# A change to a kernel

A Trainium2 kernel in Tile for eight cores. Each change is traced through the code before it is run; then its result is given, and at the end why.

## The inputs

From the reference program:

~~~python
kernel_name = 'mk_conv_attn_hybrid_d2_conv_nchw128_r2_43427f'
~~~

The reference program's inputs, by name, type and shape, before any split over the cores:

~~~text
x: bfloat16 [16, 64, 32, 32]
L0_conv_w_i2s: bfloat16 [128, 64]
L0_conv_w_left: bfloat16 [128, 32, 2]
L0_conv_b_left: bfloat16 [128]
L0_conv_w_right: bfloat16 [128, 32, 2]
L0_conv_b_right: bfloat16 [128]
L0_conv_w_skip: bfloat16 [64, 32]
L0_conv_b_skip: bfloat16 [64]
L1_attn_W_in: bfloat16 [64, 256]
L1_attn_W_delta: bfloat16 [128, 128]
L1_attn_W_B: bfloat16 [128, 128]
L1_attn_W_C: bfloat16 [128, 128]
L1_attn_W_out: bfloat16 [128, 64]
L1_attn_A: bfloat16 [128, 128]
L1_attn_D: bfloat16 [128]
L1_ffn_gate_w: bfloat16 [32, 64]
L1_ffn_gate_b: bfloat16 [32]
L1_ffn_weight1: bfloat16 [32, 65, 256]
L1_ffn_weight2: bfloat16 [32, 257, 64]
~~~

## The kernel

This version passes the check below. Parts that the changes do not touch are left out, as marked.

~~~python
from concourse import bass, mybir, masks
BF = mybir.dt.bfloat16
F32 = mybir.dt.float32
AF = mybir.ActivationFunctionType
OP = mybir.AluOpType
ENG = mybir.EngineType
_STOP = None
def input_shard_spec():
    return {"x": (("core_a", "core_b", "hbm"), None, None, None)}
def _lstm_weights(nc, ins, w, lw):
    t = {}
    t["wl"] = lw.tile([128, 32, 2], BF, name="wl")
    t["wr"] = lw.tile([128, 32, 2], BF, name="wr")
    t["wi"] = lw.tile([128, 64], BF, name="wi")
    t["ws"] = lw.tile([64, 32], BF, name="ws")
    t["brow"] = lw.tile([1, 4, 128], BF, name="brow")
    t["bsk16"] = lw.tile([128, 1], BF, name="bsk16")
    nc.sync.dma_start(out=t["wl"][:], in_=ins["L0_conv_w_left"][:, :, :])
    nc.scalar.dma_start(out=t["wr"][:], in_=ins["L0_conv_w_right"][:, :, :])
    nc.sync.dma_start(out=w["xT"][:], in_=ins["x"][:, :, :, :].rearrange("b c h w -> (b c) (h w)"))
    nc.scalar.dma_start(out=t["wi"][:], in_=ins["L0_conv_w_i2s"][:, :])
    for s in range(4):
# ... lines 23 to 29 left out
def _load_rest(nc, ins, w, sb, lw, ud):
    win = []
    for b in range(2):
        t = sb.tile([128, 256], BF, name=f"win{b}")
# ... lines 34 to 36 left out
    wcat = sb.tile([128, 3, 128], BF, name="wcat")
    nc.sync.dma_start(out=wcat[:, 0, :], in_=ins["L1_attn_W_B"][:, :])
    nc.sync.dma_start(out=wcat[:, 1, :], in_=ins["L1_attn_W_delta"][:, :])
    wc = sb.tile([128, 128], BF, name="wc")
    nc.sync.dma_start(out=wc[:], in_=ins["L1_attn_W_C"][:, :])
    A = sb.tile([128, 128], BF, name="A")
    nc.sync.dma_start(out=A[:], in_=ins["L1_attn_A"][:, :])
    gw = sb.tile([32, 64], BF, name="gw")
    nc.sync.dma_start(out=gw[:], in_=ins["L1_ffn_gate_w"][:, :])
    gb16 = sb.tile([64, 1], BF, name="gb16")
# ... lines 47 to 51 left out
    w2b = sb.tile([16, 2, 64], BF, name="w2b")
    nc.sync.dma_start(out=w2b[:], in_=ins["L1_ffn_weight2"][:, 256:257, :].rearrange("(p e) h o -> p e (h o)", e=2))
    bm = sb.tile([32, 2], BF, name="bm")
# ... lines 55 to 57 left out
    me16 = sb.tile([128, 64], BF, name="me16")
# ... lines 59 to 63 left out
    zero = lw.tile([128, 1056], BF, name="zero")
# ... lines 65 to 69 left out
    mean_w = sb.tile([128, 128], F32, name="mean_w")
# ... lines 71 to 73 left out
    mean16 = sb.tile([128, 128], BF, name="mean16")
    nc.gpsimd.tensor_copy(out=mean16[:], in_=mean_w[:])
    eps = sb.tile([128, 1], F32, name="eps")
    nc.gpsimd.memset(eps[:], 1e-5)
    nc.gpsimd.tensor_copy(out=wcat[:, 2, :], in_=w["ident"][:])
    mask = sb.tile([128, 32], BF, name="mask")
    for q in range(4):
        nc.gpsimd.tensor_copy(out=mask[q * 32:q * 32 + 32, :], in_=w["ident"][q * 32:q * 32 + 32, q * 32:q * 32 + 32])
    adg = sb.tile([128, 32, 128], BF, name="adg")
    nc.gpsimd.tensor_mul(adg[:], A[:].unsqueeze(1).to_broadcast([128, 32, 128]), mask[:].unsqueeze(2).to_broadcast([128, 32, 128]))
    onesq = sb.tile([128, 128], BF, name="onesq")
    nc.gpsimd.memset(onesq[:], 1.0)
    kqj = "p (q k j) -> p k q j"
    wz = []
    for b in range(2):
        t = sb.tile([128, 128], BF, name=f"wz{b}")
        nc.gpsimd.tensor_scalar(out=t[:].rearrange("p (k q j) -> p k q j", k=4, q=4), in0=win[b][:, 128:256].rearrange(kqj, k=4, q=4), scalar1=0.5, scalar2=None, op0=OP.mult)
        wz.append(t)
    gb = sb.tile([64, 1], F32, name="gb")
    nc.gpsimd.tensor_copy(out=gb[:], in_=gb16[:])
    gcat = sb.tile([32, 2, 64], BF, name="gcat")
    for b in range(2):
        nc.gpsimd.tensor_copy(out=gcat[:, b, :], in_=gw[:])
    gqs = [[sb.tile([128, 4, 128], BF, name=f"gq{i}{t}") for t in range(2)] for i in range(2)]
    mds = [sb.tile([128, 768], BF, name=f"md{i}") for i in range(3)]
    for t in gqs[0] + gqs[1] + mds:
        nc.gpsimd.memset(t[:], 0.0)
    w.update(bm=bm, me16=me16, mask=mask, mean16=mean16, win=win, wcat=wcat, wc=wc, mean=mean_w, eps=eps, adg=adg, onesq=onesq, wz=wz, gb=gb, gcat=gcat, w2b=w2b, gqs=gqs, mds=mds)
def _lstm(nc, tc, ins, w, sb, lw, lt, x1):
    xT = w["xT"]
    wl, wr, wi, ws, brow = lt["wl"], lt["wr"], lt["wi"], lt["ws"], lt["brow"]
    wt = [lw.tile([128, 4, 128], BF, name=f"wt{t}") for t in range(2)]
    whL = lw.tile([128, 4, 128], BF, name="whL")
    whR = lw.tile([128, 4, 128], BF, name="whR")
    skL = lw.tile([128, 128], BF, name="skL")
    skR = lw.tile([128, 128], BF, name="skR")
    dl = [lw.tile([128, 33, 34], BF, name=f"dl{i}") for i in range(2)]
    hb = [lw.tile([128, 33, 32], BF, name=f"hb{i}") for i in range(2)]
# ... lines 112 to 117 left out
    cat = lw.tile([128, 3, 128], BF, name="cat")
    cats = lw.tile([64, 4, 32], BF, name="cats")
    xm = lw.tile([128, 32, 32], BF, name="xm")
# ... lines 121 to 127 left out
    with tc.psum_pool(name="lp0", bufs=1) as lp0:
        p = lp0.tile([128, 128], BF, name="tph")
# ... lines 130 to 135 left out
        for tap in range(2):
            p = lp0.tile([128, 128], BF, name=f"tp{tap}")
            nc.tensor.transpose(p[:], cat[:, tap, :], w["ident"][:])
            for s in range(4):
                r = slice(s * 32, s * 32 + 32)
                nc.scalar.copy(wt[tap][r, :, r], p[r, :].rearrange("p (q f) -> p q f", q=4))
    cst = lw.tile([128, 32, 32], BF, name="cst")
    with tc.psum_pool(name="lp", bufs=1) as lp, tc.sbuf_pool(name="ls", bufs=3) as ls:
        pre = [lp.tile([128, 4, 256], F32, name=f"pre{k}") for k in range(4)]
        with tc.manual_schedule(engines={ENG.PE}):
            for k in range(4):
                cs = slice(k * 256, k * 256 + 256)
                for q in range(4):
                    nc.tensor.matmul(pre[k][:, q, :], whL[:, q, :], xT[:, cs], start=(q % 2 == 0), stop=True, skip_group_check=True)
                    nc.tensor.matmul(pre[k][:, q, :], whR[:, q, :], xm[:].rearrange("p h w -> p (h w)")[:, cs], start=False, stop=True, skip_group_check=True)
                for q in range(4):
                    nc.tensor.matmul(pre[k][:, q, :], brow[0:1, q, :], w["ones"][:, 0:256], start=False, stop=True, skip_group_check=True)
        for t in range(32):
            cur, prv = t % 2, (t + 1) % 2
            for k in range(4):
                rs = slice(k * 8, k * 8 + 8)
                rs1 = slice(k * 8 + 1, k * 8 + 9)
                sg = ls.tile([128, 4, 8, 32], BF, name="sg")
                nc.scalar.activation(sg[:].rearrange("p q h w -> p (q h w)"), pre[k][:].rearrange("p q n -> p (q n)"), AF.Sigmoid)
                cc = cst[:, rs, :]
                if t == 0:
                    nc.vector.tensor_mul(cc, sg[:, 2], sg[:, 3])
                else:
                    ig = ls.tile([128, 8, 32], BF, name="ig")
                    nc.vector.tensor_mul(ig[:], sg[:, 2], sg[:, 3])
                    nc.vector.tensor_mul(cc, cc, sg[:, 1])
                    nc.vector.tensor_add(cc, cc, ig[:])
                th = ls.tile([128, 8, 32], BF, name="th")
                nc.scalar.activation(th[:], cc, AF.Tanh)
                hn = hb[cur][:, rs1, :]
                nc.vector.tensor_mul(hn, sg[:, 0], th[:])
                if t < 31:
                    nc.vector.tensor_sub(dl[cur][:, rs1, 2:34], hn, hb[prv][:, rs1, :])
            for k in range(4):
                if t < 31:
                    for q in range(4):
                        o = pre[k][:, q, :].rearrange("p (h w) -> p h w", h=8)
                        nc.tensor.matmul(o, wt[0][:, q, :], dl[cur][:, k * 8:k * 8 + 8, 1:33], start=False, stop=True, skip_group_check=True)
                        nc.tensor.matmul(o, wt[1][:, q, :], dl[cur][:, k * 8 + 1:k * 8 + 9, 1:33], start=False, stop=True, skip_group_check=True)
            if t == 0:
                _load_rest(nc, ins, w, sb, lw, w["ud"])
                nc.gpsimd.tensor_copy(out=cats[:], in_=ws[:].unsqueeze(1).to_broadcast([64, 4, 32]))
                bsk = lw.tile([128, 1], F32, name="bsk")
                nc.gpsimd.tensor_copy(out=bsk[:], in_=lt["bsk16"][:])
                won = sb.tile([128, 64], BF, name="won")
                nc.sync.dma_start(out=won[:], in_=ins["L1_attn_W_out"][:, :])
                perm = sb.tile([128, 128], BF, name="perm")
                nc.gpsimd.tensor_copy(out=perm[:].rearrange("p (k q j) -> p k q j", k=4, q=4), in_=w["ident"][:].rearrange("p (q k j) -> p k q j", k=4, q=4))
                wo = sb.tile([128, 2, 128], BF, name="wo")
                nc.gpsimd.memset(wo[:], 0.0)
                gT = sb.tile([128, 64], F32, name="gT")
                nc.gpsimd.memset(gT[:], 0.0)
                w2bT = sb.tile([128, 16], F32, name="w2bT")
                woc = sb.tile([128, 2, 128], BF, name="woc")
                nc.gpsimd.memset(woc[:], 0.0)
                w.update(perm=perm, wo=wo, woc=woc, gT=gT, w2bT=w2bT)
    hf = hb[1]
    hrev = lw.tile([128, 32, 32], BF, name="hrev")
    with tc.psum_pool(name="lp2", bufs=1) as lp2:
        nc.scalar.activation(w["warm"][:], w["eps"][0:1, :], AF.Ln)
        p = lp2.tile([128, 64], BF, name="tps")
        nc.tensor.transpose(p[:], cats[:].rearrange("p s f -> p (s f)"), w["ident"][0:64, 0:64])
        for s in range(4):
            r = slice(s * 32, s * 32 + 32)
            c0 = (s % 2) * 64
            nc.scalar.copy((skL if s < 2 else skR)[r, c0:c0 + 64], p[r, :])
        for c in range(2):
            nc.vector.tensor_copy(out=hrev[:, c * 16:c * 16 + 16], in_=hf[:, c * 16:c * 16 + 16, ::-1])
            p = lp2.tile([128, 512], F32, name=f"sk{c}")
# ... lines 210 to 213 left out
        pw = lp2.tile([128, 64], F32, name="pw")
        nc.tensor.matmul(pw[:], w["perm"][:], won[:], start=True, stop=True)
        for b in range(2):
            nc.scalar.copy(w["wo"][:, b, b * 64:b * 64 + 64], pw[:])
        wm = lw.tile([128, 1], F32, name="wm")
        nc.vector.tensor_reduce(out=wm[:], in_=pw[:], axis=mybir.AxisListType.X, op=OP.add)
        nc.vector.tensor_scalar(out=wm[:], in0=wm[:], scalar1=-1.0 / 64, scalar2=None, op0=OP.mult)
        for b in range(2):
            nc.scalar.activation(w["woc"][:, b, b * 64:b * 64 + 64], pw[:], AF.Identity, bias=wm[:])
        p = lp2.tile([128, 32], BF, name="pgt")
        nc.tensor.transpose(p[:], w["gcat"][:].rearrange("p b c -> p (b c)"), w["ident"][0:32, 0:32])
        for b in range(2):
            nc.scalar.copy(w["gT"][b * 64:b * 64 + 64, :].rearrange("p (e b l) -> p e b l", e=2, b=2)[:, :, b, :], p[b * 64:b * 64 + 64, :].rearrange("p (l e) -> p e l", e=2))
        p = lp2.tile([128, 16], BF, name="pwb")
        nc.tensor.transpose(p[:], w["w2b"][:].rearrange("p e o -> p (e o)"), w["ident"][0:16, 0:16])
        nc.scalar.copy(w["w2bT"][:], p[:])
def _ssm(nc, tc, ins, w, x1, xn, finish):
    ud, wcat, wc, adg, perm, wo, mds, gqs = (w[n] for n in ("ud", "wcat", "wc", "adg", "perm", "wo", "mds", "gqs"))
    with tc.sbuf_pool(name="sw", bufs=1) as sw:
        xs = sw.tile([128, 2, 8, 2, 64], BF, name="xs")
        zs = sw.tile([128, 2, 2, 512], BF, name="zs")
        d3 = sw.tile([128, 3, 2, 512], BF, name="d3")
        CT = sw.tile([128, 2, 2, 512], BF, name="CT")
        D1 = sw.tile([128, 2, 2, 512], BF, name="D1")
        nc.gpsimd.memset(D1[:], 0.0)
        def front(lp, m0, m1, xs_pool_op):
            n = (m1 - m0) * 64
            cs = slice(m0 * 128, m1 * 128)
            ms = slice(m0, m1)
            hs = slice(m0 * 64, m1 * 64)
            pf = lp()
            for b in range(2):
                nc.tensor.matmul(pf[b][:, 0:2 * n], w["win"][b][:, 0:128], xn[:, cs], start=True, stop=True, skip_group_check=True)
                v = pf[b][:, 0:2 * n].rearrange("p (m l t) -> p t m l", m=m1 - m0, t=2)
                if b:
                    nc.vector.tensor_copy(out=xs[:, :, ms, b, :], in_=v)
                else:
                    nc.scalar.copy(xs[:, :, ms, b, :], v)
            pf = lp()
            for b in range(2):
                for t in range(2):
                    nc.tensor.matmul(pf[b][:, t * n:t * n + n], wcat[:, 1, :], xs[:, t, ms, b, :], start=True, stop=True, skip_group_check=True)
                v = pf[b][:, 0:2 * n].rearrange("p (t l) -> p t l", t=2)
                if b:
                    nc.vector.tensor_copy(out=d3[:, 0:2, b, hs], in_=v)
                else:
                    nc.scalar.copy(d3[:, 0:2, b, hs], v)
                xs_pool_op.tensor_add(d3[:, 2, b, hs], d3[:, 0, b, hs], d3[:, 1, b, hs])
        with tc.psum_pool(name="lnp", bufs=1) as lp, tc.psum_pool(name="sp0", bufs=2) as sp0, tc.sbuf_pool(name="sz", bufs=1) as sz:
            ce = sz.tile([128, 1024], F32, name="ce")
            sq = sz.tile([128, 1024], BF, name="sq")
            rs = sz.tile([128, 1024], F32, name="rs")
            pv = lp.tile([128, 1024], F32, name="pv")
            pm = lp.tile([128, 1024], F32, name="pm")
# ... lines 268 to 275 left out
            nc.scalar.activation(rs[:], rs[:], AF.Exp, scale=-0.5)
            nc.vector.tensor_mul(xn[:, 0:128], ce[:, 0:128], rs[:, 0:128])
            nc.vector.tensor_mul(xn[:, 128:512], ce[:, 128:512], rs[:, 128:512])
            nc.gpsimd.tensor_mul(xn[:, 512:1024], ce[:, 512:1024], rs[:, 512:1024])
            nc.sync.dma_start(out=w["ced"][:, :], in_=ce[:])
            def lpa():
                return [sp0.tile([128, 512], F32, name=f"pf{b}") for b in range(2)]
            front(lpa, 0, 1, nc.vector)
            front(lpa, 1, 4, nc.gpsimd)
        with tc.sbuf_pool(name="sA", bufs=6, reuse_waits="tile") as sA, tc.sbuf_pool(name="sB", bufs=5, reuse_waits="tile") as sB, \
             tc.sbuf_pool(name="sc", bufs=2, reuse_waits="tile") as sc, tc.sbuf_pool(name="sd", bufs=1, reuse_waits="tile") as sd, \
             tc.psum_pool(name="pa", bufs=2, reuse_waits="tile") as pa, tc.psum_pool(name="pb", bufs=3, reuse_waits="tile") as pb, \
             tc.psum_pool(name="py", bufs=1, reuse_waits="tile") as py:
            side, sideD = {}, {}
            def at(d, i, f):
                d.setdefault(i, []).append(f)
            def back(c, b, i0):
                cs = slice(c * 512, c * 512 + 512)
                ms = slice(c * 4, c * 4 + 4)
                hs = slice(c * 256, c * 256 + 256)
                h = {}
                def s0():
                    pg = pa.tile([128, 2, 256], F32, name="pg")
                    for t in range(2):
                        nc.tensor.matmul(pg[:, t], wc[:], xs[:, t, ms, b, :], start=True, stop=True, skip_group_check=True)
                    nc.scalar.copy(CT[:, b, :, hs], pg[:])
                def s1():
                    h["z"] = pa.tile([128, 512], F32, name="pg")
                    nc.tensor.matmul(h["z"][:], w["wz"][b][:], xn[:, cs], start=True, stop=True)
                    h["sg"] = sd.tile([128, 512], BF, name="sg")
                    nc.scalar.activation(h["sg"][:], h["z"][:], AF.Tanh)
                def s2():
                    v = "p (l t) -> p t l"
                    nc.vector.scalar_tensor_tensor(out=zs[:, b, :, hs], in0=h["sg"][:].rearrange(v, t=2), scalar=1.0, in1=h["z"][:].rearrange(v, t=2), op0=OP.add, op1=OP.mult)
                def s3():
                    h["p5"] = pa.tile([128, 4, 64], F32, name="pg")
                    nc.tensor.matmul(h["p5"][:], wcat[:, 0, :], xs[:, 0, ms, b, :], start=True, stop=True)
                def s4():
                    G = sd.tile([128, 4, 64], BF, name="G")
                    nc.vector.tensor_mul(G[:], xs[:, 0, ms, b, :], h["p5"][:])
                    h["CG"] = sd.tile([128, 256], BF, name="CG")
                    nc.gpsimd.tensor_mul(h["CG"][:], G[:].rearrange("p m l -> p (m l)"), CT[:, b, 0, hs])
                def s5():
                    h["p6"] = pa.tile([128, 256], F32, name="pg")
                    nc.tensor.matmul(h["p6"][:], w["onesq"][:], h["CG"][:], start=True, stop=True)
                def s6():
                    nc.vector.tensor_mul(D1[:, b, 0, hs], d3[:, 0, b, hs], h["p6"][:])
                at(side, i0, s0)
                at(side, i0 + 1, s1)
                at(sideD, i0 + 1, s2)
                at(side, i0 + 2, s3)
                at(sideD, i0 + 2, s4)
                at(side, i0 + 5, s5)
                at(sideD, i0 + 5, s6)
            def front2(i0):
                h = {}
                ms, hs = slice(4, 8), slice(256, 512)
                def f0(b):
                    pg = pa.tile([128, 512], F32, name="pg")
                    nc.tensor.matmul(pg[:], w["win"][b][:, 0:128], xn[:, 512:1024], start=True, stop=True)
                    nc.scalar.copy(xs[:, :, ms, b, :], pg[:].rearrange("p (m l t) -> p t m l", m=4, t=2))
                def f1(b):
                    pg = pa.tile([128, 2, 256], F32, name="pg")
                    for t in range(2):
                        nc.tensor.matmul(pg[:, t], wcat[:, 1, :], xs[:, t, ms, b, :], start=True, stop=True, skip_group_check=True)
                    nc.scalar.copy(d3[:, 0:2, b, hs], pg[:])
                    nc.gpsimd.tensor_add(d3[:, 2, b, hs], d3[:, 0, b, hs], d3[:, 1, b, hs])
                for b in range(2):
                    at(side, i0 + 2 * b, lambda b=b: f0(b))
                    at(side, i0 + 4 + 2 * b, lambda b=b: f1(b))
            back(0, 0, 1)
            back(0, 1, 7)
            front2(18)
            back(1, 0, 34)
            back(1, 1, 42)
            toks, Ss, P1s, yps = {}, {}, {}, {}
            aas, a12s, injs, pxs, b1s, m1s = {}, {}, {}, {}, {}, {}
            build = []
            def tok(m):
                res = []
                pt = pa.tile([128, 2, 512], F32, name="pg")
                for t in range(2):
                    nc.tensor.matmul(pt[:, t, 0:384], xs[:, t, m].rearrange("p b l -> p (b l)"), wcat[:].rearrange("p a n -> p (a n)"), start=True, stop=True, skip_group_check=True)
                tk = sc.tile([128, 2, 384], BF, name="tk")
                nc.scalar.copy(tk[:], pt[:, :, 0:384])
                for t in range(2):
                    U = sc.tile([128, 32, 128], BF, name=f"U{t}")
                    Gq = gqs[m % 2][t]
                    res.append((Gq, U))
                    if m:
                        db = ud[m % 2][t]
                        nc.sync.dma_start(out=db[:, :].rearrange("q (j s) -> q j s", j=32)[:, :, 0:128], in_=tk[:, t, 128:256])
                        for q in range(4):
                            nc.sync.dma_start(out=U[q * 32:q * 32 + 32], in_=db[q:q + 1, 0:131072].rearrange("a (j l d) -> (a j) l d", j=32, l=32))
                    for q in (0, 2, 1, 3):
                        r = slice(q * 32, q * 32 + 32)
                        eng = nc.gpsimd if m or q % 2 else nc.vector
                        eng.tensor_mul(Gq[r, q, :], tk[r, t, 0:128], tk[r, t, 256:384])
                def ubuild(k):
                    for t in range(2):
                        eng = nc.gpsimd if k else nc.vector
                        uv = res[t][1][:].rearrange("p l (q k j) -> p k l q j", q=4, k=4)[:, k]
                        dv = tk[:, t, 128:256].rearrange("p (q k j) -> p k q j", q=4, k=4)[:, k]
                        eng.tensor_mul(uv, dv.unsqueeze(1).to_broadcast([128, 32, 4, 8]), w["mask"][:].unsqueeze(2).unsqueeze(3).to_broadcast([128, 32, 4, 8]))
                if m == 0:
                    build.append(ubuild)
                toks[m] = res
            yorder = [(b, t, l) for t in (1, 0) for b in range(2) for l in range(32)]
            yq = []
            def ymm(wu, idx):
                b, t, l = yorder[idx]
                src = (P1s if t == 0 else Ss)[wu][:, b, :, l]
                nc.tensor.matmul(yps[wu][:, b, t, l:l + 1], src, CT[:, b, t, wu * 32 + l:wu * 32 + l + 1], start=False, stop=True, skip_group_check=True)
            def ynext():
                if yq:
                    ymm(*yq.pop(0))
            def yinit(wu):
                yp = py.tile([128, 2, 2, 32], F32, name="yp")
                yps[wu] = yp
                nc.tensor.matmul(yp[:], perm[:], D1[:, :, :, wu * 32:wu * 32 + 32], start=True, stop=True, skip_group_check=True)
            def yfin(wu):
                zv = zs[:, :, :, wu * 32:wu * 32 + 32]
                nc.vector.tensor_mul(zv, zv, yps[wu][:])
            def mdset(wu):
                cp = (lambda o, i: nc.vector.tensor_copy(out=o, in_=i)) if wu == 0 else (lambda o, i: nc.sync.dma_start(out=o, in_=i))
                md = mds[wu % 3]
                ps = slice(wu * 32, wu * 32 + 32)
                for q in range(4):
                    r = slice(q * 32, q * 32 + 32)
                    cp(md[r, q * 128:q * 128 + 128].rearrange("p (t b l) -> p t b l", t=2, b=2), d3[r, 0:2, :, ps])
                    o = md[r, 512 + (q // 2) * 128:640 + (q // 2) * 128].rearrange("p (b q l) -> p b q l", b=2, q=2)
                    cp(o[:, :, q % 2, :], d3[r, 2, :, ps])
            def evac(s):
                return s % 4 == 3
            def u_view(s, t):
                wu, g = s // 8, s % 8
                k, h = g // 2, g % 2
                G, U = toks[wu // 2][t]
                return G, U[:].rearrange("p l (q k j) -> p q k j l", q=4, k=4)[:, h * 2:h * 2 + 2, k]
            def arg(s, part):
                wu, g = s // 8, s % 8
                k, h = g // 2, g % 2
                md = mds[wu % 3]
                ops = []
                hold = {}
                def alloc():
                    hold["pg"] = pa.tile([128, 1024], F32, name="pg")
                    if part == 0:
                        aas[s] = sA.tile([128, 16, 2, 2, 32], BF, name="aa")
                    elif part == 2:
                        a12s[s] = sB.tile([128, 2, 16, 32], F32, name="a12")
                    elif part == 3:
                        b1s[s] = sd.tile([128, 2, 16, 32], BF, name="b1")
                def mm(j):
                    if j == 0:
                        alloc()
                    pg = hold["pg"]
                    if part < 2:
                        nc.tensor.matmul(pg[:, j * 256:j * 256 + 256], adg[:, k * 8 + part * 4 + j, :], md[:, h * 256:h * 256 + 256], start=True, stop=True, skip_group_check=True)
                    elif part == 2:
                        nc.tensor.matmul(pg[:, j * 128:j * 128 + 128], adg[:, k * 8 + j, :], md[:, 512 + h * 128:640 + h * 128], start=True, stop=True, skip_group_check=True)
                    else:
                        G, uv = u_view(s, 0)
                        nc.tensor.matmul(pg[:, j * 512:j * 512 + 512].rearrange("p (q j l) -> p q j l", q=2, j=8), G[:, j * 2 + wu % 2, :], uv, start=True, stop=True, skip_group_check=True)
                    ynext()
                    if j == n - 1:
                        if part < 2:
                            aav = aas[s][:].rearrange("p (q a j) t b l -> p a q j (t b l)", q=2, a=2)
                            nc.scalar.activation(aav[:, part], pg[:].rearrange("p (j q x) -> p q j x", j=4, q=2), AF.Exp)
                        elif part == 2:
                            nc.scalar.activation(a12s[s][:].rearrange("p b (q j) l -> p (b q) j l", q=2), pg[:].rearrange("p (j x l) -> p x j l", j=8, x=4), AF.Exp)
                        else:
                            nc.scalar.copy(b1s[s][:].rearrange("p b d l -> p (b d l)"), pg[:])
                n = (4, 4, 8, 2)[part]
                return [lambda j=j: mm(j) for j in range(n)]
            def run(ops):
                for o in ops:
                    o()
            def injms(s):
                wu, g = s // 8, s % 8
                if wu:
                    injs[s] = sB.tile([128, 2, 16], BF, name="inj")
                    nc.gpsimd.tensor_mul(injs[s][:], a12s[s][:, :, :, 0], Ss[wu - 1][:, :, g * 16:g * 16 + 16, 31])
                if s > 2:
                    nc.gpsimd.memset(a12s[s][:, :, :, 0:1], 0.0)
            def bx1(i):
                s, b = i // 2, i % 2
                if evac(s):
                    return
                G, uv = u_view(s, 0)
                pxs[i] = pb.tile([128, 16, 32], F32, name="px")
                nc.tensor.matmul(pxs[i][:].rearrange("p (q j) l -> p q j l", q=2), G[:, b * 2 + (s // 8) % 2, :], uv, start=True, stop=True, skip_group_check=True)
            def m1(i):
                s, b = i // 2, i % 2
                if not evac(s):
                    nc.vector.tensor_mul(pxs[i][:], aas[s][:, :, 1, b, :], pxs[i][:])
                elif b == 0:
                    m1s[s] = sd.tile([128, 2, 16, 32], BF, name="m1")
                    nc.vector.tensor_mul(m1s[s][:], aas[s][:, :, 1, :, :].rearrange("p d b l -> p b d l"), b1s[s][:])
            def bx2(i):
                s, b = i // 2, i % 2
                wu = s // 8
                if evac(s):
                    pxs[i] = pb.tile([128, 16, 32], F32, name="px")
                G, uv = u_view(s, 1)
                px = pxs[i]
                pv = px[:].rearrange("p (q j) l -> p q j l", q=2)
                if evac(s):
                    nc.tensor.matmul(pv, G[:, b * 2 + wu % 2, :], uv, start=True, stop=True, skip_group_check=True)
                    nc.tensor.matmul(px[:], w["ident"][:], m1s[s][:, b], start=False, stop=True, skip_group_check=True)
                else:
                    nc.tensor.matmul(pv, G[:, b * 2 + wu % 2, :], uv, start=False, stop=True, skip_group_check=True)
                if wu:
                    nc.tensor.matmul(px[:, :, 0], w["ident"][:], injs[s][:, b, :], start=False, stop=True, skip_group_check=True)
            def scan(i):
                s, b = i // 2, i % 2
                wu, g = s // 8, s % 8
                if s < 3 and b == 0:
                    nc.vector.memset(a12s[s][:, :, :, 0:1], 0.0)
                nc.vector.tensor_tensor_scan(Ss[wu][:, b, g * 16:g * 16 + 16, :].rearrange("p d l -> p (d l)"), a12s[s][:, b].rearrange("p d l -> p (d l)"), pxs[i][:].rearrange("p d l -> p (d l)"), 0.0, op0=OP.mult, op1=OP.add)
            def p1c(s):
                wu, g = s // 8, s % 8
                gs = slice(g * 16, g * 16 + 16)
                if g == 0:
                    P1s[wu] = sc.tile([128, 2, 128, 32], BF, name="P1")
                if wu:
                    a1 = aas[s][:, :, 0, :, :].rearrange("p d b l -> p b d l")
                    nc.gpsimd.tensor_mul(P1s[wu][:, :, gs, 0], a1[:, :, :, 0], Ss[wu - 1][:, :, gs, 31])
                else:
                    nc.gpsimd.memset(P1s[wu][:, :, gs, 0:1], 0.0)
            def p1(s):
                wu, g = s // 8, s % 8
                gs = slice(g * 16, g * 16 + 16)
                a1 = aas[s][:, :, 0, :, :].rearrange("p d b l -> p b d l")
                nc.gpsimd.tensor_mul(P1s[wu][:, :, gs, 1:32], a1[:, :, :, 1:32], Ss[wu][:, :, gs, 0:31])
            with tc.manual_schedule(engines={ENG.PE, ENG.DVE, ENG.Pool, ENG.Activation}):
# ... lines 512 to 522 left out
                for part in range(3):
                    run(arg(1, part))
                bx2(0)
                build[0](2)
                for part in range(3):
                    run(arg(2, part))
                build[0](3)
                for i in range(256):
                    s = i // 2
                    wu, g = s // 8, s % 8
                    if i % 16 == 0:
                        Ss[wu] = sc.tile([128, 2, 128, 32], BF, name="S")
                        if wu and wu < 15:
                            mdset(wu + 1)
                    if wu % 2 == 0 and i % 16 == 8 and wu < 14:
                        tok(wu // 2 + 1)
                    for f in side.get(i, ()):
                        f()
                    if i + 2 < 256:
                        bx1(i + 2)
                    if i + 1 < 256:
                        m1(i + 1)
                    if wu:
                        if i % 16 == 0:
                            yinit(wu - 1)
                        yq.extend((wu - 1, n) for n in range((i % 16) * 10, min(128, (i % 16) * 10 + 10)))
                    pre, post = [], []
                    if s + 3 < 128:
                        ev = arg(s + 3, 3) if evac(s + 3) else []
                        if i % 2 == 0:
                            A0, A1 = arg(s + 3, 0), arg(s + 3, 1)
                            if ev:
                                pre, post = A0, A1
                            else:
                                pre, post, rest = A0, A1[:2], A1[2:]
                                B = arg(s + 3, 2)
                            if ev:
                                rest, B = [], arg(s + 3, 2)
                        elif ev:
                            pre, post = B, ev
                        else:
                            pre, post = rest + B[:3], B[3:]
                    early = evac(s) and i % 2 == 0
                    if early:
                        bx2(i + 1)
                    run(pre)
                    if i + 1 < 256 and not early:
                        bx2(i + 1)
                    run(post)
                    while yq:
                        ynext()
                    scan(i)
                    for f in sideD.get(i, ()):
                        f()
                    if i % 16 == 13 and wu:
                        yfin(wu - 1)
                    if i % 2:
                        if s + 1 < 128:
                            p1c(s + 1)
                        if s + 3 < 128:
                            injms(s + 3)
# ... lines 584 to 588 left out
        with tc.sbuf_pool(name="late", bufs=1, reuse_waits="tile") as late:
            _moe(nc, tc, ins, w, x1, zs, late, finish)
def _moe(nc, tc, ins, w, x1, zs, mw, finish):
    wo, woc = w["wo"], w["woc"]
    ce1 = mw.tile([128, 1024], F32, name="ce1")
    nc.sync.dma_start(out=ce1[:], in_=w["ced"][:, :])
    w1 = mw.tile([65, 32, 256], BF, name="w1")
    nc.sync.dma_start(out=w1[:], in_=ins["L1_ffn_weight1"][:, :, :].rearrange("e d h -> d e h"))
    w2 = mw.tile([128, 2, 32, 64], BF, name="w2")
    for hh in range(2):
        nc.sync.dma_start(out=w2[:, hh], in_=ins["L1_ffn_weight2"][:, hh * 128:hh * 128 + 128, :].rearrange("e h o -> h e o"))
    ce = mw.tile([128, 1024], F32, name="ce2")
    t2 = mw.tile([128, 1024], F32, name="t2")
    sq = mw.tile([128, 1024], BF, name="sq2")
    cb = mw.tile([128, 1024], BF, name="cb2")
    lg = mw.tile([64, 1024], F32, name="lg")
    rs = mw.tile([64, 1024], F32, name="rs2")
    XT = mw.tile([128, 8, 128], BF, name="XT")
    WT = mw.tile([128, 8, 64], BF, name="WT")
    t16 = mw.tile([64, 16], F32, name="t16")
    p65 = mw.tile([65, 32, 2], BF, name="p65")
    nc.gpsimd.memset(p65[64:65], 1.0)
    mine = [mw.tile([128, 512], BF, name=f"mine{c}") for c in range(2)]
    halves = [slice(0, 512), slice(512, 1024)]
    with tc.psum_pool(name="mp0", bufs=1, reuse_waits="tile") as mp:
        v = "p (l t) -> p t l"
        pv = mp.tile([64, 1024], F32, name="pv2")
        plg = mp.tile([64, 1024], F32, name="plg")
        pc = [mp.tile([128, 2, 256], F32, name=f"pc{c}") for c in range(2)]
        po = [mp.tile([128, 2, 256], F32, name=f"po{c}") for c in range(2)]
        for c, cs in enumerate(halves):
            hs = slice(c * 256, c * 256 + 256)
            for b in range(2):
                nc.tensor.matmul(pc[c][:], woc[:, b, :], zs[:, b, :, hs], start=(b == 0), stop=(b == 1))
            nc.vector.tensor_add(ce[:, cs].rearrange(v, t=2), pc[c][:], ce1[:, cs].rearrange(v, t=2))
            nc.scalar.activation(sq[:, cs], ce[:, cs], AF.Square)
        for c, cs in enumerate(halves):
# ... lines 626 to 629 left out
        for c, cs in enumerate(halves):
            nc.tensor.matmul(plg[:, cs], w["gT"][:], ce[:, cs], start=True, stop=True)
        for c, cs in enumerate(halves):
            nc.vector.tensor_mul(lg[:, cs], rs[:, cs], plg[:, cs])
            nc.vector.max(out=t16[:, c * 8:c * 8 + 8], in_=lg[:, cs])
        for c, cs in enumerate(halves):
            hs = slice(c * 256, c * 256 + 256)
            px = pc[c][:].rearrange("p t l -> p (t l)").bitcast(BF)[:, 0:512]
            for i in range(4):
                nc.tensor.transpose(px[:, i * 128:i * 128 + 128], cb[:, c * 512 + i * 128:c * 512 + i * 128 + 128], w["ident"][:])
            nc.scalar.copy(XT[:, c * 4:c * 4 + 4].rearrange("p i c -> p (i c)"), px)
            for b in range(2):
                nc.tensor.matmul(po[c][:], wo[:, b, :], zs[:, b, :, hs], start=(b == 0), stop=(b == 1))
        top = mw.tile([64, 8], F32, name="top")
        nc.vector.max(out=top[:], in_=t16[:])
        off = mw.tile([64, 2], F32, name="off")
        nc.vector.tensor_tensor(out=off[:, 0:1], in0=top[:, 0:1], in1=w["gb"][:], op=OP.add)
        nc.vector.tensor_tensor(out=off[:, 1:2], in0=w["gb"][:], in1=off[:, 0:1], op=OP.subtract)
        pr = mw.tile([64, 1024], F32, name="pr")
        pr2 = mw.tile([64, 1024], F32, name="pr2")
        top8 = mw.tile([64, 8], F32, name="top8")
        sm = mw.tile([64, 1], F32, name="sm")
# ... lines 652 to 655 left out
        Wt = mw.tile([64, 1024], BF, name="Wt")
        Wr = mw.tile([64, 1024], BF, name="Wr")
        for c, cs in enumerate(halves):
# ... lines 659 to 661 left out
        rsm = mw.tile([64, 1], F32, name="rsm")
        nc.vector.reciprocal(rsm[:], sm[:])
        dg = mw.tile([64, 64], BF, name="dg")
        nc.vector.tensor_scalar(out=dg[:], in0=w["ident"][0:64, 0:64], scalar1=rsm[:], scalar2=None, op0=OP.mult)
        Wn = mw.tile([64, 1024], BF, name="Wn")
        for c, cs in enumerate(halves):
            nc.vector.tensor_add(t2[:, cs].rearrange(v, t=2), po[c][:], x1[:, cs].rearrange(v, t=2))
        nc.vector.tensor_scalar(out=Wn[:], in0=Wt[:], scalar1=rsm[:], scalar2=None, op0=OP.mult)
    G = mw.tile([128, 2, 32, 2], BF, name="Ge")
    oT = mw.tile([128, 2, 16], BF, name="oT")
    obd = mw.tile([64, 2, 64], BF, name="obd")
    with tc.psum_pool(name="mp1", bufs=1, reuse_waits="tile") as mp:
        pw = mp.tile([128, 8, 64], F32, name="pw")
        for c in range(2):
            for i in range(c * 4, c * 4 + 4):
                nc.tensor.matmul(pw[:, i, :], Wr[:, i * 128:i * 128 + 128], dg[:], start=True, stop=True, skip_group_check=True)
        nc.vector.tensor_copy(out=WT[:], in_=pw[:])
        for b in range(2):
            pp = mp.tile([64, 2, 16], F32, name=f"pp{b}")
# ... lines 681 to 683 left out
        ph = mp.tile([128, 2, 32, 2], F32, name="ph")
        for hh in range(2):
            for e in range(32):
                nc.tensor.matmul(ph[:, hh, e, :], w1[:, e, hh * 128:hh * 128 + 128], p65[:, e, :], start=True, stop=True, skip_group_check=True)
        nc.scalar.activation(G[:], ph[:], AF.Gelu)
        pq = mp.tile([128, 16, 2, 2], F32, name="pq")
        for l in range(16):
            for hh in range(2):
                nc.tensor.matmul(pq[:, l], w2[:, hh, 2 * l:2 * l + 2, :].rearrange("p e o -> p (e o)"), G[:, hh, 2 * l:2 * l + 2, :], start=(hh == 0), stop=(hh == 1), skip_group_check=True)
        for e2 in range(2):
            r = slice(e2 * 64, e2 * 64 + 64)
            nc.vector.tensor_add(oT[r], pq[r, :, e2, :].rearrange("p l b -> p b l"), w["w2bT"][r].unsqueeze(1).to_broadcast([64, 2, 16]))
        pe = mp.tile([32, 128], BF, name="pe")
# ... lines 697 to 699 left out
        for c, cs in enumerate(halves):
            p = mp.tile([128, 512], F32, name=f"pm{c}")
# ... lines 702 to 704 left out
        for c, cs in enumerate(halves):
            nc.vector.tensor_copy(out=mine[c][:], in_=t2[:, cs])
    finish(mine, mw)
def _finish(nc, tc, out, gather, mine, mw):
    if not gather:
        for c in range(2):
            nc.sync.dma_start(out=out[0:2, :, c * 16:c * 16 + 16, :].rearrange("b c h w -> (b c) (h w)"), in_=mine[c][:])
        return
    every = [mw.tile([128, 8, 512], BF, name=f"every{c}") for c in range(2)]
    with tc.collective(replica_groups=[list(range(8))], shared_outs=[every[0][:], every[1][:]], sems=2) as cc:
# ... lines 715 to 720 left out
def _body(tc, ins, outs, gather):
    nc = tc.nc
    out = outs[0]
    with tc.sbuf_pool(name="g", bufs=1) as sb, tc.tile_pool(name="dram", bufs=1, space=bass.MemoryType.DRAM) as dp:
        w = {}
        w["ud"] = [[dp.tile([4, 135168], BF, name=f"ud{i}{t}") for t in range(2)] for i in range(2)]
        w["ced"] = dp.tile([128, 1024], F32, name="ced")
        w["xT"] = sb.tile([128, 1024], BF, name="xT")
        x1 = sb.tile([128, 1024], F32, name="x1")
        xb = sb.tile([128, 1024], BF, name="xb")
        ident = sb.tile([128, 128], BF, name="ident")
        masks.make_identity(nc, ident[:])
        ones = sb.tile([1, 512], BF, name="ones")
        nc.gpsimd.memset(ones[:], 1.0)
        warm = sb.tile([1, 1], F32, name="warm")
        w.update(ident=ident, ones=ones, warm=warm)
        nc.scalar.activation(warm[:], ones[0:1, 0:1], AF.Sigmoid)
        with tc.sbuf_pool(name="lw", bufs=1) as lw:
            lt = _lstm_weights(nc, ins, w, lw)
            _lstm(nc, tc, ins, w, sb, lw, lt, x1)
        _ssm(nc, tc, ins, w, x1, xb, lambda mine, mw: _finish(nc, tc, out, gather, mine, mw))
def kernel(tc, ins, outs):
    _body(tc, ins, outs, True)
~~~

## The check

Each version is built for the chip and then run in the instruction-level simulator with its race detector on. The run must end, and the outputs must be finite and agree with the reference within bounds. A version can fail by a data race, a semaphore race, a deadlock, NaN or inf, wrong values, a read of memory that it has not written, or a refusal by the build. The simulator fills memory that was never written with NaN and refuses most reads of bytes that still belong to an earlier tile. Tile gives a tile its slot at its first write; tiles of one tag take their slots in the order in which the code first writes them, while other ready work may be reordered; a deadlock over slots is found when the kernel is built.

## Change 1, to the kernel above

~~~diff
--- before.py
+++ after.py
@@ -286,68 +286,66 @@
              tc.sbuf_pool(name="sc", bufs=2, reuse_waits="tile") as sc, tc.sbuf_pool(name="sd", bufs=1, reuse_waits="tile") as sd, \
              tc.psum_pool(name="pa", bufs=2, reuse_waits="tile") as pa, tc.psum_pool(name="pb", bufs=3, reuse_waits="tile") as pb, \
              tc.psum_pool(name="py", bufs=1, reuse_waits="tile") as py:
-            side, sideD = {}, {}
-            def at(d, i, f):
-                d.setdefault(i, []).append(f)
-            def back(c, b, i0):
+            side = {}
+            def at(i, f):
+                side.setdefault(i, []).append(f)
+            def spare():
+                return py.tile([128, 512], F32, name="yp")
+            def back(c, b, slots):
                 cs = slice(c * 512, c * 512 + 512)
                 ms = slice(c * 4, c * 4 + 4)
                 hs = slice(c * 256, c * 256 + 256)
                 h = {}
                 def s0():
-                    pg = pa.tile([128, 2, 256], F32, name="pg")
+                    p = spare()
                     for t in range(2):
-                        nc.tensor.matmul(pg[:, t], wc[:], xs[:, t, ms, b, :], start=True, stop=True, skip_group_check=True)
-                    nc.scalar.copy(CT[:, b, :, hs], pg[:])
+                        nc.tensor.matmul(p[:, t * 256:t * 256 + 256], wc[:], xs[:, t, ms, b, :], start=True, stop=True, skip_group_check=True)
+                    nc.scalar.copy(CT[:, b, :, hs], p[:].rearrange("p (t l) -> p t l", t=2))
                 def s1():
-                    h["z"] = pa.tile([128, 512], F32, name="pg")
-                    nc.tensor.matmul(h["z"][:], w["wz"][b][:], xn[:, cs], start=True, stop=True)
-                    h["sg"] = sd.tile([128, 512], BF, name="sg")
-                    nc.scalar.activation(h["sg"][:], h["z"][:], AF.Tanh)
+                    p = spare()
+                    nc.tensor.matmul(p[:], w["wz"][b][:], xn[:, cs], start=True, stop=True)
+                    sg = sd.tile([128, 2, 256], BF, name="sg")
+                    v = p[:].rearrange("p (l t) -> p t l", t=2)
+                    nc.scalar.activation(sg[:], v, AF.Tanh)
+                    nc.scalar.copy(zs[:, b, :, hs], v)
+                    h["sg"] = sg
+                def s1d():
+                    nc.vector.scalar_tensor_tensor(out=zs[:, b, :, hs], in0=h["sg"][:], scalar=1.0, in1=zs[:, b, :, hs], op0=OP.add, op1=OP.mult)
                 def s2():
-                    v = "p (l t) -> p t l"
-                    nc.vector.scalar_tensor_tensor(out=zs[:, b, :, hs], in0=h["sg"][:].rearrange(v, t=2), scalar=1.0, in1=h["z"][:].rearrange(v, t=2), op0=OP.add, op1=OP.mult)
+                    p = spare()
+                    nc.tensor.matmul(p[:, 0:256], wcat[:, 0, :], xs[:, 0, ms, b, :], start=True, stop=True)
+                    h["CG"] = sd.tile([128, 256], BF, name=f"CG{b}")
+                    nc.scalar.copy(h["CG"][:], p[:, 0:256])
+                    nc.gpsimd.tensor_mul(h["CG"][:], h["CG"][:], CT[:, b, 0, hs])
+                    nc.gpsimd.tensor_mul(h["CG"][:].rearrange("p (m l) -> p m l", m=4), h["CG"][:].rearrange("p (m l) -> p m l", m=4), xs[:, 0, ms, b, :])
                 def s3():
-                    h["p5"] = pa.tile([128, 4, 64], F32, name="pg")
-                    nc.tensor.matmul(h["p5"][:], wcat[:, 0, :], xs[:, 0, ms, b, :], start=True, stop=True)
-                def s4():
-                    G = sd.tile([128, 4, 64], BF, name="G")
-                    nc.vector.tensor_mul(G[:], xs[:, 0, ms, b, :], h["p5"][:])
-                    h["CG"] = sd.tile([128, 256], BF, name="CG")
-                    nc.gpsimd.tensor_mul(h["CG"][:], G[:].rearrange("p m l -> p (m l)"), CT[:, b, 0, hs])
-                def s5():
-                    h["p6"] = pa.tile([128, 256], F32, name="pg")
-                    nc.tensor.matmul(h["p6"][:], w["onesq"][:], h["CG"][:], start=True, stop=True)
-                def s6():
-                    nc.vector.tensor_mul(D1[:, b, 0, hs], d3[:, 0, b, hs], h["p6"][:])
-                at(side, i0, s0)
-                at(side, i0 + 1, s1)
-                at(sideD, i0 + 1, s2)
-                at(side, i0 + 2, s3)
-                at(sideD, i0 + 2, s4)
-                at(side, i0 + 5, s5)
-                at(sideD, i0 + 5, s6)
-            def front2(i0):
-                h = {}
+                    p = spare()
+                    nc.tensor.matmul(p[:, 0:256], w["onesq"][:], h["CG"][:], start=True, stop=True)
+                    nc.scalar.copy(D1[:, b, 0, hs], p[:, 0:256])
+                    nc.gpsimd.tensor_mul(D1[:, b, 0, hs], D1[:, b, 0, hs], d3[:, 0, b, hs])
+                for i, f in zip(slots, (s0, s1, s2, s3)):
+                    at(i, f)
+                at(slots[1] + 2, s1d)
+            def front2(slots):
                 ms, hs = slice(4, 8), slice(256, 512)
                 def f0(b):
-                    pg = pa.tile([128, 512], F32, name="pg")
-                    nc.tensor.matmul(pg[:], w["win"][b][:, 0:128], xn[:, 512:1024], start=True, stop=True)
-                    nc.scalar.copy(xs[:, :, ms, b, :], pg[:].rearrange("p (m l t) -> p t m l", m=4, t=2))
+                    p = spare()
+                    nc.tensor.matmul(p[:], w["win"][b][:, 0:128], xn[:, 512:1024], start=True, stop=True)
+                    nc.scalar.copy(xs[:, :, ms, b, :], p[:].rearrange("p (m l t) -> p t m l", m=4, t=2))
                 def f1(b):
-                    pg = pa.tile([128, 2, 256], F32, name="pg")
+                    p = spare()
                     for t in range(2):
-                        nc.tensor.matmul(pg[:, t], wcat[:, 1, :], xs[:, t, ms, b, :], start=True, stop=True, skip_group_check=True)
-                    nc.scalar.copy(d3[:, 0:2, b, hs], pg[:])
+                        nc.tensor.matmul(p[:, t * 256:t * 256 + 256], wcat[:, 1, :], xs[:, t, ms, b, :], start=True, stop=True, skip_group_check=True)
+                    nc.scalar.copy(d3[:, 0:2, b, hs], p[:].rearrange("p (t l) -> p t l", t=2))
                     nc.gpsimd.tensor_add(d3[:, 2, b, hs], d3[:, 0, b, hs], d3[:, 1, b, hs])
                 for b in range(2):
-                    at(side, i0 + 2 * b, lambda b=b: f0(b))
-                    at(side, i0 + 4 + 2 * b, lambda b=b: f1(b))
-            back(0, 0, 1)
-            back(0, 1, 7)
-            front2(18)
-            back(1, 0, 34)
-            back(1, 1, 42)
+                    at(slots[b], lambda b=b: f0(b))
+                    at(slots[2 + b], lambda b=b: f1(b))
+            back(0, 0, (1, 2, 3, 9))
+            back(0, 1, (4, 5, 7, 12))
+            front2((29, 30, 45, 46))
+            back(1, 0, (61, 62, 77, 78))
+            back(1, 1, (93, 94, 109, 110))
             toks, Ss, P1s, yps = {}, {}, {}, {}
             aas, a12s, injs, pxs, b1s, m1s = {}, {}, {}, {}, {}, {}
             build = []
@@ -390,12 +388,12 @@
                 if yq:
                     ymm(*yq.pop(0))
             def yinit(wu):
-                yp = py.tile([128, 2, 2, 32], F32, name="yp")
+                yp = py.tile([128, 512], F32, name="yp")[:, 0:128].rearrange("p (b t l) -> p b t l", b=2, t=2)
                 yps[wu] = yp
-                nc.tensor.matmul(yp[:], perm[:], D1[:, :, :, wu * 32:wu * 32 + 32], start=True, stop=True, skip_group_check=True)
+                nc.tensor.matmul(yp, perm[:], D1[:, :, :, wu * 32:wu * 32 + 32], start=True, stop=True, skip_group_check=True)
             def yfin(wu):
                 zv = zs[:, :, :, wu * 32:wu * 32 + 32]
-                nc.vector.tensor_mul(zv, zv, yps[wu][:])
+                nc.vector.tensor_mul(zv, zv, yps[wu])
             def mdset(wu):
                 cp = (lambda o, i: nc.vector.tensor_copy(out=o, in_=i)) if wu == 0 else (lambda o, i: nc.sync.dma_start(out=o, in_=i))
                 md = mds[wu % 3]
@@ -536,8 +534,6 @@
                             mdset(wu + 1)
                     if wu % 2 == 0 and i % 16 == 8 and wu < 14:
                         tok(wu // 2 + 1)
-                    for f in side.get(i, ()):
-                        f()
                     if i + 2 < 256:
                         bx1(i + 2)
                     if i + 1 < 256:
@@ -545,7 +541,7 @@
                     if wu:
                         if i % 16 == 0:
                             yinit(wu - 1)
-                        yq.extend((wu - 1, n) for n in range((i % 16) * 10, min(128, (i % 16) * 10 + 10)))
+                        yq.extend((wu - 1, n) for n in range((i % 16) * 11, min(128, (i % 16) * 11 + 11)))
                     pre, post = [], []
                     if s + 3 < 128:
                         ev = arg(s + 3, 3) if evac(s + 3) else []
@@ -562,19 +558,16 @@
                             pre, post = B, ev
                         else:
                             pre, post = rest + B[:3], B[3:]
-                    early = evac(s) and i % 2 == 0
-                    if early:
-                        bx2(i + 1)
                     run(pre)
-                    if i + 1 < 256 and not early:
+                    if i + 1 < 256:
                         bx2(i + 1)
                     run(post)
                     while yq:
                         ynext()
                     scan(i)
-                    for f in sideD.get(i, ()):
+                    for f in side.get(i, ()):
                         f()
-                    if i % 16 == 13 and wu:
+                    if i % 16 == 12 and wu:
                         yfin(wu - 1)
                     if i % 2:
                         if s + 1 < 128:
~~~

### Trace

1. Hunks in order.
   - Hunk 1: `side`/`sideD` become one dict. `spare()` returns a `[128, 512]` F32 tile named `yp` from `py` (bufs=1). `back` and `front2` move from `pa` tag `pg` to that tag. SwiGLU-style gate work goes through `zs`, `CG` through `CG0`/`CG1`, and `D1` is written by a copy and then multiplied on GpSimd.
   - Hunk 2: `yinit`'s tile becomes a view of `[:, 0:128]`, and `yfin` uses that view.
   - Hunks 3 to 5: the side call moves after `scan(i)`, `yq` goes from 10 to 11 entries per trip, `early` is dropped, and `yfin` moves from trip 13 to trip 12.

2. PSUM capacity. `pg` is up to 4 KiB, so 2 banks times 2 slots is 4 banks; `px` takes 3; `yp` is 512 × 4 = 2048 bytes, 1 bank. The total is 8 of 8, as before. In `sd`, `sg`+`G`+`CG` was 1024+512+512 bytes; `sg`+`CG0`+`CG1` is the same 2048.

3. Is the `yq` schedule complete before the earlier `yfin`? With 11 per trip, trip 0 gives 0..10, trip 5 gives 55..65, trip 10 gives 110..120, and trip 11 gives `range(121, min(128, 132))`, which is 121..127. Trip 12 gives `range(132, 128)`, empty. `while yq: ynext()` drains each trip. All 128 columns are therefore issued at trip 11, and `yfin` at trip 12 comes after them.

4. Single slot of `yp`: can a `spare()` land while `yp` is held? In block wu the hold runs from `yinit(wu - 1)` at i%16 = 0 to `yfin` at i%16 = 12.
   - Block 0 has no `yinit`; its slots 1,2,3,4,5,7,9,12 use the bank one after another.
   - The later slots 29,30,45,46,61,62,77,78,93,94,109,110 are all 13 or 14 modulo 16. Trip 29 follows `yfin(0)` at 28; trip 30's copy precedes `yinit(1)` at 32.
   - Every `spare()` is written and read within one side function, so no reader comes after the next first write. `s1d` reads `h["sg"]` and `zs`, not PSUM. PE, DVE, Pool and Activation are all under `manual_schedule`, and the code order is a serial order that satisfies every slot wait of `yp`. No cycle arises here.

5. `sg` (bufs=1): it is written at trip 2 and read by `s1d` at 4; then 5 and 7; 62 and 64; 94 and 96. Each read precedes the next allocation. At trip 7 the list holds `s2` of b=1 and then `s1d`; they share nothing.

6. Values through `zs`. `v = p[:].rearrange("p (l t) -> p t l", t=2)` is `[128, 2, 256]`, matching `sg` and `zs[:, b, :, hs]`. `wz` holds the 0.5 factor, so (tanh + 1) · z is what the old `s2` formed; z is now rounded to bf16 first, a small loss. The in-place update has input and output at the same addresses, element by element. `yfin(0)` reads `zs` at trip 28, after `s1d` at 4 and 7. For the second half `yfin(8)` is at 9·16+12 = 156, after 64 and 96.

7. `CG` and `D1`. `s2` copies the B product, then multiplies by `CT[:, b, 0, hs]` ([128, 256]) and by `xs[:, 0, ms, b, :]` ([128, 4, 64], viewed as m=4). The same three factors appear as before. GpSimd cannot reach PSUM, as the Trainium skill's PSUM page states; both Pool multiplies and the `D1` one take SBUF operands only, because ScalarE evacuates first. `CT` for the pair is written at trips 1 and 4, before `s2` at 3 and 7. `CG0` lives 3 to 9 and 77 to 78; `CG1` 7 to 12 and 109 to 110. `yinit(0)` at 16 reads `D1` after 9 and 12; `yinit(8)` at 144 comes after 78 and 110.

8. `front2` moves from trips 18..24 to 29,30,45,46. Who reads those bytes first? `tok(4)` runs at wu=6, i=104, and reads `xs` m=4. `mdset(8)` runs at wu=7, i=112, and reads `d3` columns 256 up. `back(1, 0)` starts at 61. All come later. `ymm(8, …)` reads `CT`'s second half from 144, written at 61 and 93.

9. Faster `yq` also reads `P1s` earlier: index 64 (t=0) now falls in trip 5, formerly trip 6. Where `p1(s)` is called lies in left-out lines 584 to 588. `sA` bounds the lag: `aa` for s+3 is allocated in s's even trip, so a lag L keeps L+4 tiles live and 6 slots allow L ≤ 2. The last group's `p1` is then issued by i%16 = 3, before trip 5. With t=1 first, trip 0 reads `Ss`, whose final scan was at the preceding trip. Later finishes at trip 11 only relax reuse of `S` and `P1`.

10. Dropping `early`. For s=3: trip 5 allocates `px` for 6 in `bx2(6)`; trip 6's `bx1(8)` allocates 8, then `bx2(7)` allocates 7. Live are 6, 8, 7, equal to 3 slots, and 5 was scanned in trip 5. Trip 7's `bx1(9)` needs only `scan(6)`, already issued. `m1s[3]` is made by `m1(6)` in trip 5, before `bx2(7)`. The move changes time only.
   - Open `pg` tiles shrink in number, since side work no longer takes `pa`.

11. PSUM flags. `s0` and `f1` write two halves of one bank with `start=True` each. The Trainium skill (PSUM page) says a first-flag clears bits and not data, so the first half survives, and nothing accumulates onto it. `yinit` starts the bank afresh before its `start=False` columns, so spare leftovers do not add in. One ScalarE engine does all reads of a spare bank, and it follows the matmuls through Tile's dependency.

12. Shapes. `p[:, 0:256]` against `xs[:, 0, ms, b, :]` pairs 256 with 4×64, as `pf[b][:, t * n:t * n + n]` does in `front`, still in the code. `yps[wu][:, b, t, l:l + 1]` indexes a four-dimensional view of contiguous columns. All printed uses of `sideD` and the old `at(d, …)` are replaced.

13. Weighing. No fault was found. The riskiest new access is the shared single `yp` bank; it is closed by `if i % 16 == 12 and wu:` together with slots at 13 and 14. What remains is the left-out tail lines and extra bf16 rounding. The forecast is a pass.

Verdict before the run: it passes the check (chance of passing: 88 in 100).

### Result

The version passed the check.

## Why change 1 passed

A near version deadlocked:

~~~text
concourse.bass_interp.DeadlockException: Deadlock detected!
Tile CG_3051 (needed by I-3052, InstTensorCopy from kernel.py::318) is waiting for a slot of tag 'CG' (without tag= or offset=, a tile's tag is its name) of pool 'sd' (bufs=1); all of that tag's slots are held by CG_2960.
Tile pg_3095 (needed by I-3096, InstMatmult from kernel.py::432) is waiting for a slot of tag 'pg' (without tag= or offset=, a tile's tag is its name) of pool 'pa' (bufs=2); all of that tag's slots are held by pg_3059, pg_3087.
If the tiles on a line above must be live at the same time, raise bufs= for their tag or give some of them another tag.
[cut]
~~~

From that version to this one:

~~~diff
--- before.py
+++ after.py
@@ -315,5 +315,5 @@
                     p = spare()
                     nc.tensor.matmul(p[:, 0:256], wcat[:, 0, :], xs[:, 0, ms, b, :], start=True, stop=True)
-                    h["CG"] = sd.tile([128, 256], BF, name="CG")
+                    h["CG"] = sd.tile([128, 256], BF, name=f"CG{b}")
                     nc.scalar.copy(h["CG"][:], p[:, 0:256])
                     nc.gpsimd.tensor_mul(h["CG"][:], h["CG"][:], CT[:, b, 0, hs])
@@ -344,7 +344,7 @@
             back(0, 0, (1, 2, 3, 9))
             back(0, 1, (4, 5, 7, 12))
-            front2((30, 31, 46, 47))
-            back(1, 0, (62, 63, 78, 79))
-            back(1, 1, (94, 95, 110, 111))
+            front2((29, 30, 45, 46))
+            back(1, 0, (61, 62, 77, 78))
+            back(1, 1, (93, 94, 109, 110))
             toks, Ss, P1s, yps = {}, {}, {}, {}
             aas, a12s, injs, pxs, b1s, m1s = {}, {}, {}, {}, {}, {}
@@ -542,5 +542,5 @@
                         if i % 16 == 0:
                             yinit(wu - 1)
-                        yq.extend((wu - 1, n) for n in range((i % 16) * 10, min(128, (i % 16) * 10 + 10)))
+                        yq.extend((wu - 1, n) for n in range((i % 16) * 11, min(128, (i % 16) * 11 + 11)))
                     pre, post = [], []
                     if s + 3 < 128:
@@ -568,5 +568,5 @@
                     for f in side.get(i, ()):
                         f()
-                    if i % 16 == 13 and wu:
+                    if i % 16 == 12 and wu:
                         yfin(wu - 1)
                     if i % 2:
~~~

The easiest place to break is the `CG` tile, because the two `back` calls overlap in time. `back(0, 0, (1, 2, 3, 9))` writes it at trip 3 and last reads it in the `onesq` matmul at trip 9. `back(0, 1, (4, 5, 7, 12))` first writes its own at trip 7. Pool `sd` has bufs=1. `name=f"CG{b}"` gives each b its own tag, hence its own slot.

The near version uses `name="CG"`. Its message has `CG_3051` (needed by I-3052, InstTensorCopy) waiting while `CG_2960` holds the only slot: the trip 7 copy against the tile that trip 9 still has to read, since no other two `CG` lifetimes overlap. That copy is on Activation, under `manual_schedule`. The evacuations that would free `pg_3059` and `pg_3087`, tiles numbered after that copy and so issued later in the code, stand behind it, so the matmul needing `pg_3095` stops PE, and PE never reaches trip 9.

The rule, from the message: without `tag=` or `offset=`, a tile's tag is its name, and a first write waits until a slot of that tag is free. The other hunks move `yfin` and the side slots together (13 with 14 and 15; 12 with 13 and 14), so either set keeps the single `yp` slot free. The build finds the cycle, so the near version never reaches a chip.

The trace in hindsight. The forecast was right. Step 7 decided it: "`CG0` lives 3 to 9 and 77 to 78; `CG1` 7 to 12 and 109 to 110", recounted and correct. It did not say that bufs=1 would make one shared tag deadlock on the 7 to 9 overlap, and step 13 ranked the `yp` bank first.

Step 9 is false at "Later finishes at trip 11": with 10 per trip the last entries, 120 to 127, came at trip 12, so trip 11 is earlier. Its conclusion on slot reuse stands.

Step 9 inferred the place of `p1(s)`, in left-out lines, from the 6 `sA` slots. The pass settles, for the checker, step 13's doubts about extra bf16 rounding and the left-out tail lines.

To carry over. When side work under a manual schedule is respread over trips, list the first write and last read of each bufs=1 tag across all callers. If two lifetimes overlap, as 3 to 9 and 7 to 12 do here, give them different tags or more slots, or move their trips apart.
